# A change to a kernel

A Trainium2 kernel in raw Bass. Each change is traced through the code before it is run; then its result is given, and at the end why.

## The inputs

From the reference program:

~~~python
kernel_name = 'mk_decoder_preln_d1_seqx_r2_84d666'
~~~

The reference program's inputs, by name, type and shape:

~~~text
x: float32 [16, 100, 512]
ctx_1024: float32 [16, 722, 512]
L0_attn_WQ: float32 [512, 2048]
L0_attn_bQ: float32 [2048]
L0_attn_WK: float32 [512, 512]
L0_attn_bK: float32 [512]
L0_attn_WV: float32 [512, 2048]
L0_attn_bV: float32 [2048]
L0_attn_WO: float32 [512, 512]
L0_attn_bO: float32 [512]
L0_attn_sink_scalars: float32 [64]
L0_attn_v_nulls: float32 [64, 32]
L0_xattn_Wq: float32 [512, 512]
L0_xattn_bq: float32 [512]
L0_xattn_Wk: float32 [512, 512]
L0_xattn_bk: float32 [512]
L0_xattn_Wv: float32 [512, 512]
L0_xattn_bv: float32 [512]
L0_xattn_Wo: float32 [512, 512]
L0_xattn_bo: float32 [512]
L0_ffn_w_freq_real: float32 [512, 512]
L0_ffn_w_freq_imag: float32 [512, 512]
L0_ffn_bias: float32 [512]
~~~

## The kernel

This version passes the check below. Parts that the changes do not touch are left out, as marked.

~~~python
from contextlib import ExitStack
import numpy as np
import concourse.bass as bass
import concourse.mybir as mybir
F32 = mybir.dt.float32
F32R = mybir.dt.float32r
ALU = mybir.AluOpType
ACT = mybir.ActivationFunctionType
AX = mybir.AxisListType
B, T, D, KV = 16, 100, 512, 722
DH, NH, NBR = 32, 16, 4
CC = D // 128
BRANCHES = [(16, 0), (128, 16), (128, 0), (256, 144)]
LIVE = [br for br, (high, low) in enumerate(BRANCHES) if low < T]
NL = len(LIVE)
assert LIVE == list(range(NL)) and NL == NBR - 1
TOPK = 32
SCALE = DH ** -0.5
LN_EPS = 1e-5
RMS_EPS = float(np.finfo(np.float32).eps)
REMOVED = -3.0e38
# ... lines 22 to 26 left out
    def count(self, per, k):
        n = self.const * per + k
        return n if self.reg is None else self.reg * (self.factor * per) + n
def need(eng, sem, value):
    if not isinstance(value, int) or value > 0:
        eng.wait_ge(sem, value)
def settle(eng):
    eng.nop(nofuse=True)
class Order:
    def __init__(self, eng, sem):
        self.eng, self.sem, self.n = eng, sem, 0
    def mark(self, ins):
        ins.then_inc(self.sem, 1)
        self.n += 1
        return self.n
    def after(self, n):
        self.eng.wait_ge(self.sem, n)
# ... lines 44 to 52 left out
def row_stats(dve, order, x, stats, mv, done):
    order.after(order.mark(dve.bn_stats(stats, x)))
    order.after(order.mark(dve.bn_aggr(mv, stats)))
    dve.tensor_scalar(mv[:, 1:2], mv[:, 1:2], LN_EPS, None, ALU.add).then_inc(done, 1)
def spectral_program(nc, A, M):
    FOLDS = ("pp", "mp", "pm", "mm")
    even, pairs, odd = slice(0, D // 2 + 1), slice(1, D // 2), slice(D // 2 + 1, D)
    with ExitStack() as ctx:
        sb = lambda n, s, d=F32: ctx.enter_context(nc.sbuf_tensor("sp_" + n, s, d))
        sem = lambda n: ctx.enter_context(nc.semaphore("sp_" + n))
        W = {n: sb("W" + n, [128, CC, D]) for n in FOLDS}
        Y = W["pp"]
        G, X = sb("G", [128, CC, D]), sb("X", [128, CC, D])
        signs = sb("signs", [128, CC, 4, 2])
        acc = ctx.enter_context(nc.psum_tensor("sp_acc", [128, 2 * CC, 512], F32))
        signs_in, order_sem = sem("signs_in"), sem("order")
# ... lines 69 to 72 left out
        def _(sp):
            sp.dma_start(signs[:, :, :, :], A["fold_signs"]).then_inc(signs_in, 16)
            for c in range(CC):
                rows = slice(128 * c, 128 * c + 128)
                for n in FOLDS:
                    sp.dma_start(W[n][:, c, :], A["W" + n][rows, :]).then_inc(loaded[c], 16)
                sp.dma_start(G[:, c, :], A["dft"][rows, :]).then_inc(loaded[c], 16)
        @block.vector
        def _(dve):
            order = Order(dve, order_sem)
            dve.wait_ge(signs_in, 16)
            for c in range(CC):
                dve.wait_ge(loaded[c], 16 * (len(FOLDS) + 1))
                done = {0: order.mark(dve.tensor_scalar(Y[:, c, even], Y[:, c, even], signs[:, c, 0, 0:1], None,
                                                        ALU.mult))}
                for f in (1, 2, 3):
                    for kind in range(2):
                        cols = odd if kind else (even if FOLDS[f] == "pm" else pairs)
                        if kind in done:
                            order.after(done[kind])
                        done[kind] = order.mark(dve.scalar_tensor_tensor(
                            Y[:, c, cols], W[FOLDS[f]][:, c, cols], signs[:, c, f, kind:kind + 1], Y[:, c, cols],
                            ALU.mult, ALU.add))
                order.after(order.n)
# ... lines 97 to 114 left out
        def _(act):
            for c in range(CC):
                act.wait_ge(x_mm, c + 1)
                act.activation(X[:, c, :], acc[:, c, :], ACT.Copy).then_inc(x_ready, 1)
            for c in range(CC):
                act.wait_ge(m_mm, c + 1)
                act.activation(M[:, c, :], acc[:, CC + c, :], ACT.Copy, scale=1.0 / D).then_inc(m_ready, 1)
def self_program(nc, A, x1_dram):
    NQ = NL * D
    NQK = NQ + D
    QB = NQK // D
# ... lines 126 to 132 stand in the diff
        sb = lambda n, s, d=F32: ctx.enter_context(nc.sbuf_tensor("sa_" + n, s, d))
        ps = lambda n, s: ctx.enter_context(nc.psum_tensor("sa_" + n, s, F32))
        sem = lambda n: ctx.enter_context(nc.semaphore("sa_" + n))
        heads = lambda t, n: t.rearrange("p (h d) -> p h d", h=n)
        WqkH, WqkL = sb("WqkH", [128, CC, NQK], F32R), sb("WqkL", [128, CC, NQK], F32R)
        WvH, WvL = sb("WvH", [128, CC, SV * D], F32R), sb("WvL", [128, CC, SV * D], F32R)
        Wv, WO = sb("Wv", [128, CC, (NBR - SV) * D]), sb("WO", [128, CC, D])
        ident = sb("ident", [128, 128])
        cos, sin = sb("cos", [T, DH // 2]), sb("sin", [T, DH // 2])
        bias_qk, bias_o = sb("bias_qk", [T, NQK]), sb("bias_o", [T, D])
        bv3, vn3, es3, k3, r3, cb = (sb(n, [128, CC]) for n in ("bv3", "vn3", "es3", "k3", "r3", "cb"))
        bvl = sb("bvl", [128, NL, CC])
        xin, xn, xres, x1 = (sb(n, [T, D]) for n in ("xin", "xn", "xres", "x1"))
        stats, mv, rstd = sb("stats", [T, 6]), sb("mv", [T, 2]), sb("rstd", [T, 1])
        xT = sb("xT", [128, CC, T])
        xTh, xTl = sb("xTh", [128, CC, T], F32R), sb("xTl", [128, CC, T], F32R)
# ... lines 149 to 160 stand in the diff
        setup_in, null_in = sem("setup_in"), sem("null_in")
        dve_order, pool_order = sem("dve_order"), sem("pool_order")
        staged = [sem(f"staged{r}") for r in range(RING)]
        hi_made, lo_made = sem("hi_made"), sem("lo_made")
        sink_steps, null_weights, null_values = sem("sink_steps"), sem("null_weights"), sem("null_values")
        xn_ready, xres_ready = sem("xn_ready"), sem("xres_ready")
        var_ready, rstd_ready, ss_ready, norm_ready = (sem(n) for n in ("var_ready", "rstd_ready", "ss_ready", "norm_ready"))
        xT_mm, xT_hi, xT_copy, xT_lo, sum_ready = (sem(n) for n in ("xT_mm", "xT_hi", "xT_copy", "xT_lo", "sum_ready"))
        v3_mm, out3_ready = sem("v3_mm"), sem("out3_ready")
        qk_mm, qk_ready, sq_ready, roped = sem("qk_mm"), sem("qk_ready"), sem("sq_ready"), sem("roped")
# ... lines 171 to 178 stand in the diff
        UNITS += [(A["WV"], piece(n), WvH, WvL, c, piece(n)) for c in range(CC) for n in range(SV)]
        stage = [E[:, :, :, :].rearrange("p h n q -> p (h n q)")[:, piece(u)] for u in range(RING)]
        sinks0, tanh0, exp0 = (qk[0:1, 64 * n:64 * n + NH * NL] for n in range(3))
        SETUP = [
            (WO[:, :, :], A["WO"].rearrange("(c p) o -> p c o", p=128)),
            (ident[:, :], A["ident"]), (cos[:, :], A["cos"]), (sin[:, :], A["sin"]),
            (bias_qk[:, 0:NQ], A["bQ"][0:1, 0:NQ].broadcast_to((T, NQ))),
            (bias_qk[:, NQ:NQK], A["bK"][0:1, :].broadcast_to((T, D))),
            (bias_o[:, :], A["bO"][0:1, :].broadcast_to((T, D))),
            (bv3[:, :], A["bV_cols"][:, NL * CC:]),
            (vn3[:, :], A["v_nulls_cols"][:, NL * CC:]),
# ... lines 190 to 200 stand in the diff
            body(At(0), cur=True, prev=False, nxt=True)
            body(At(1), cur=True, prev=True, nxt=True)
            with eng.Fori(2, B - 1) as i:
                body(At(0, i), cur=True, prev=True, nxt=True)
            body(At(B - 1), cur=True, prev=True, nxt=False)
            body(At(B), cur=False, prev=True, nxt=False)
        def batch_of(dram, b, n):
            i = b.const + n if b.reg is None else b.reg + (b.const + n)
            return dram[bass.ds(i, 1)].rearrange("o t d -> (o t) d")
        @block.sync
        def _(sp):
# ... lines 212 to 216 left out
            def body(b, cur, prev, nxt):
                if nxt:
                    need(sp, xn_ready, b.count(1, 1))
                    sp.dma_start(xin[:, :], batch_of(A["x"], b, 1)).then_inc(x_in, 16)
                if prev:
                    need(sp, x1_ready, b.count(1, -1))
                    sp.dma_start(xres[:, :], batch_of(A["x"], b, -1)).then_inc(xres_in, 16)
                    sp.wait_ge(x1_ready, b.count(1, 0))
                    sp.dma_start(batch_of(x1_dram, b, -1), x1[:, :]).then_inc(x1_out, 16)
            each_batch(sp, body)
            sp.wait_ge(x1_out, 16 * B)
        @block.gpsimd
        def _(pool):
            for t, a in SETUP:
                pool.dma_start(t, a).then_inc(setup_in, 16)
            pool.wait_ge(null_weights, 1)
# ... lines 233 to 240 stand in the diff
            one = pool.to_reg(1.0)
            def body(b, cur, prev, nxt):
                bn = b.next()
                if nxt:
                    pool.wait_ge(var_ready, bn.count(1, 1))
                    pool.tensor_tensor(rstd[:, :], mv[:, 1:2], minus_half[:, 0:1], ALU.pow).then_inc(rstd_ready, 1)
                if prev:
                    pool.wait_ge(xres_in, b.count(16, 0))
                    pool.tensor_tensor(xres[:, :], xres[:, :], bias_o[:, :], ALU.add).then_inc(xres_ready, 1)
                for g in range(QB + 1):
                    if cur and g < NH // 4:
                        pool.wait_ge(e_ready, b.count(NH, 4 * g + 4))
                        order.mark(pool.tensor_tensor(step[:, :], minus_half[0:1, 0:1], minus_half[0:1, 0:1], ALU.mult))
                        for br in LIVE:
                            high, low = BRANCHES[br]
                            part = E[0:T, 4 * g:4 * g + 4, br, :]
                            windows = [(-low, 1)] + ([(high - 1, -1)] if high < T else [])
                            for base, sign in windows:
                                order.after(order.n)
                                ins = pool.affine_select(
                                    out=part, in_=part, compare_op=ALU.is_ge, fill=one, base=base,
                                    pattern=[[0, 4], [sign, T]], channel_multiplier=-sign)
                                if (g, br, sign) == (NH // 4 - 1, LIVE[-1], windows[-1][1]):
                                    ins.then_inc(masked, 1)
                                else:
                                    order.mark(ins)
                    if nxt and g:
                        part = ss[:, NH * (g - 1):NH * g]
                        pool.wait_ge(ss_ready, bn.count(QB, g))
                        pool.tensor_tensor(part, part, minus_half[:, 0:NH], ALU.pow).then_inc(norm_ready, 1)
                order.finish()
            each_batch(pool, body)
        @block.scalar
        def _(act):
            for u, (_, _, high, _, c, to) in enumerate(UNITS):
                act.wait_ge(staged[u % RING], 16 * (u // RING + 1))
                act.activation(high[:, c, to], stage[u % RING], ACT.Copy).then_inc(hi_made, 1)
# ... lines 278 to 282 left out
            act.activation(es3[:, :], r3[:, :], ACT.Exp).then_inc(sink_steps, 1)
            act.wait_ge(sink_steps, 4)
            act.wait_ge(lo_made, len(UNITS))
            for br in range(NL):
                w = exp0[:, NH * br:NH * br + NH].unsqueeze(2).broadcast_to((1, NH, T))
                last = act.activation(E[0:1, :, br, :], w, ACT.Copy)
            last.then_inc(null_weights, 1)
# ... lines 290 to 302 stand in the diff
                                       ACT.Copy).then_inc(hT_hi, 1)
                if nxt:
                    act.wait_ge(xT_mm, bn.count(1, 1))
                    act.activation(xTh[:, :, :], heads(pt[:, 0:CC * T], CC), ACT.Copy).then_inc(xT_hi, 1)
                for g in range(QB + 1):
                    if cur and g < NH // 4:
                        for h in range(4 * g, 4 * g + 4):
                            act.wait_ge(s_mm, b.count(NH, h + 1))
                            act.activation(E[0:T, h, :, :], heads(pq[0:T, h % 4, 0:NL * T], NL), ACT.Exp).then_inc(e_ready, 1)
                    if nxt and g:
                        n = g - 1
                        if n == 0:
                            need(act, hT_mm, bn.count(QC // 4, 0))
                        act.wait_ge(qk_ready, bn.count(QB, g))
                        act.activation(rq[:, D * n:D * n + D], qk[:, D * n:D * n + D], ACT.Square).then_inc(sq_ready, 1)
            each_batch(act, body)
        @block.vector
        def _(dve):
            for u, (_, _, high, low, c, to) in enumerate(UNITS):
                dve.wait_ge(hi_made, u + 1)
                dve.tensor_tensor(low[:, c, to], stage[u % RING], high[:, c, to].bitcast(F32),
                                  ALU.subtract).then_inc(lo_made, 1)
# ... lines 325 to 338 stand in the diff
            dve.wait_ge(sink_steps, 4)
            then(dve.tensor_tensor(k3[:, :], es3[:, :], vn3[:, :], ALU.mult))
            then(dve.scalar_tensor_tensor(k3[:, :], bv3[:, :], float(T), k3[:, :], ALU.mult, ALU.add))
            then(dve.tensor_scalar(r3[:, :], es3[:, :], float(T), float(NBR), ALU.add, ALU.mult))
            then(dve.reciprocal(r3[:, :], r3[:, :]))
            order.finish()
            half = DH // 2
            qk3, rq3 = heads(qk[:, :], HEADS), heads(rq[:, :], HEADS)
            even, odd = qk3[:, :, 0:DH:2], qk3[:, :, 1:DH:2]
            first, second = rq3[:, :, 0:half], rq3[:, :, half:DH]
            t3 = heads(tmp[:, 0:HEADS * half], HEADS)
            cos3, sin3 = (t[:, :].unsqueeze(1).broadcast_to((T, HEADS, DH // 2)) for t in (cos, sin))
            def body(b, cur, prev, nxt):
                bn = b.next()
# ... lines 353 to 363 stand in the diff
                    dve.tensor_scalar(xn[:, :], xin[:, :], mv[:, 0:1], rstd[:, :],
                                      ALU.subtract, ALU.mult).then_inc(xn_ready, 1)
                if cur:
                    for g in range(QC // 4):
                        dve.wait_ge(hT_hi, b.count(QC // 4, g + 1))
                        dve.tensor_tensor(qkTl[:, 4 * g:4 * g + 4, :], heads(pp[:, qk_bank(g), 0:4 * T], 4),
                                          qkTh[:, 4 * g:4 * g + 4, :].bitcast(F32), ALU.subtract).then_inc(hT_lo, 1)
                if prev:
                    need(dve, x1_out, b.count(16, -16))
                    dve.wait_ge(xres_ready, b.count(1, 0))
                    dve.wait_ge(y_mm, b.count(1, 0))
                    dve.tensor_tensor(x1[:, :], pw[0:T, :], xres[:, :], ALU.add).then_inc(x1_ready, 1)
                if nxt:
                    dve.wait_ge(xT_hi, bn.count(1, 1))
                    dve.tensor_copy(xT[:, :, :], heads(pt[:, 0:CC * T], CC)).then_inc(xT_copy, 1)
                    dve.wait_ge(xT_copy, bn.count(1, 1))
                    dve.tensor_tensor(xTl[:, :, :], xT[:, :, :], xTh[:, :, :].bitcast(F32), ALU.subtract).then_inc(xT_lo, 1)
                    for n in range(QB + 1):
                        if n < QB:
                            dve.wait_ge(qk_mm, bn.count(QB, n + 1))
                            dve.tensor_tensor(qk[:, D * n:D * n + D], pp[0:T, qk_bank(n), :],
                                              bias_qk[:, D * n:D * n + D], ALU.add).then_inc(qk_ready, 1)
                        if n:
                            part = ss[:, NH * (n - 1):NH * n]
                            dve.wait_ge(sq_ready, bn.count(QB, n))
                            ins = dve.tensor_reduce(part, rq3[:, NH * (n - 1):NH * n, :], AX.X, ALU.add)
                            if n <= NL:
                                then(ins)
                                ins = dve.tensor_scalar(part, part, 1.0 / DH, RMS_EPS, ALU.mult, ALU.add)
# ... lines 393 to 398 stand in the diff
                    order.mark(dve.tensor_tensor(first, even, cos3, ALU.mult))
                    then(dve.tensor_tensor(second, even, sin3, ALU.mult))
                    then(dve.tensor_tensor(first, first, t3, ALU.subtract))
                    then(dve.tensor_tensor(t3, odd, cos3, ALU.mult))
                    dve.tensor_tensor(second, second, t3, ALU.add).then_inc(roped, 1)
                if cur:
                    dve.wait_ge(v3_mm, b.count(1, 1))
# ... lines 406 to 428 stand in the diff
        def _(pe):
            pe.wait_ge(lo_made, CC * QB)
            def body(b, cur, prev, nxt):
                bn = b.next()
                for br in range(NL):
                    if cur:
                        if br < 2:
                            pe.wait_ge(qk_ready, b.count(QB, QB - br))
                        else:
                            pe.wait_ge(v_ready, b.count(NL, br - 1))
                        if not prev and br == 0:
                            pe.wait_ge(lo_made, len(UNITS))
                        for c in range(CC):
                            if br < SV:
                                last = split3(pe, pp[0:T, v_bank(br), :], xTh[:, c, :], xTl[:, c, :],
                                              WvH[:, c, piece(br)], WvL[:, c, piece(br)], c == 0, c == CC - 1)
                            else:
# ... lines 446 to 456 stand in the diff
                        if g < 2:
                            pe.wait_ge(v_ready, b.count(NL, 2 + g))
                        else:
                            pe.wait_ge(hT_lo, b.count(QC // 4, g - 1))
                        for i in range(4):
                            last = pe.transpose(pp[:, qk_bank(g), T * i:T * i + T],
# ... lines 463 to 475 stand in the diff
                if cur:
                    pe.wait_ge(hT_lo, b.count(QC // 4, QC // 4))
                for n in range(QB):
# ... lines 479 to 485 stand in the diff
                            q = lambda t: t[rows, g:NL * 4:4, :]
                            k = lambda t: t[rows, NL * 4 + g, :]
                            split3(pe, heads(pq[0:T, h % 4, 0:NL * T], NL), k(qkTh), k(qkTl), q(qkTh), q(qkTl),
                                   True, True).then_inc(s_mm, 1)
                    if nxt:
                        if n == 0:
                            pe.wait_ge(xT_lo, bn.count(1, 1))
                        if n < 2:
                            need(pe, hT_lo, b.count(QC // 4, 3 + n))
                        else:
                            pe.wait_ge(qk_ready, bn.count(QB, n - 1))
                        cols = slice(D * n, D * n + D)
                        for c in range(CC):
                            last = split3(pe, pp[0:T, qk_bank(n), :], xTh[:, c, :], xTl[:, c, :],
                                          WqkH[:, c, cols], WqkL[:, c, cols], c == 0, c == CC - 1)
                        last.then_inc(qk_mm, 1)
                if cur:
                    pe.wait_ge(sum_ready, b.count(1, 1))
                    need(pe, x1_ready, b.count(1, 0))
                    for o in range(CC):
                        for c in range(CC):
                            last = pe.matmul(pw[:, o:o + 1], Wv[:, c, NQ - SV * D + 128 * o:NQ - SV * D + 128 * o + 128],
                                             xsum[:, c:c + 1], start=c == 0, stop=c == CC - 1)
                    last.then_inc(v3_mm, 1)
                if cur:
                    pe.wait_ge(v_ready, b.count(NL, NL))
# ... lines 512 to 523 stand in the diff
    def __init__(self, i):
        self.i = i
        self.rest = i == 12
        self.g, self.t = divmod(i, 3)
        self.rows = 4 * self.REST if self.rest else 128
        self.dims = 128 if self.rest else 2 * DH
    def blocks(self):
        if self.rest:
            return [(DH * g, slice(self.REST * g, self.REST * (g + 1)), 3 * DH, g, slice(T - self.REST, T))
                    for g in range(4)]
        out = []
        for n in range(2):
            h = self.t + n
            lo, hi = max(128 * self.t, T * h), min(128 * self.t + 128, T * h + T)
            out.append((DH * n, slice(lo - 128 * self.t, hi - 128 * self.t), DH * h, self.g, slice(lo - T * h, hi - T * h)))
        return out
def cross_program(nc, A, M, x1_dram, out_dram):
    NT = 13
    STEPS = [[Tile(i) for i in range(NT)][2 * s:2 * s + 2] for s in range(7)]
    TILES = [t for s in STEPS for t in s]
    KC = 6
# ... lines 545 to 548 left out
    RING = 4
    SLICES = [(half, kind, n) for half in range(2) for kind, n in
              [("K", g) for g in range(4)] + [("V", 3 * half + k) for k in range(3)]]
# ... lines 552 to 554 left out
    with ExitStack() as ctx:
        sb = lambda n, s, d=F32: ctx.enter_context(nc.sbuf_tensor("ca_" + n, s, d))
        ps = lambda n, s: ctx.enter_context(nc.psum_tensor("ca_" + n, s, F32))
        sem = lambda n: ctx.enter_context(nc.semaphore("ca_" + n))
# ... lines 559 to 561 left out
        ident = sb("ident", [128, 128])
# ... lines 563 to 571 left out
        V = [sb(f"V{p}", [128, KC, D]) for p in range(2)]
# ... lines 573 to 575 left out
        S = [sb(f"S{r}", [128, KV]) for r in range(RING)]
        E = [sb(f"E{r}", [128, KV]) for r in range(RING)]
# ... lines 578 to 582 left out
        ctxT = sb("ctxT", [128, CC, T])
# ... lines 584 to 606 left out
        y_mm, x2_ready, x2f_ready, f_mm, out_ready = (sem(n) for n in ("y_mm", "x2_ready", "x2f_ready", "f_mm", "out_ready"))
        SETUP = [(WqT[:, :, :], A["WqT"].rearrange("(c p) o -> p c o", p=128)),
                 (WoT[:, :, :], A["WoT"].rearrange("(c p) o -> p c o", p=128)),
                 (ident[:, :], A["ident"]), (tail_keys[:, :], A["tail_keys"]),
                 (bq[:, :], A["xbq"]), (bk[:, :], A["xbk"]), (bv[:, :], A["xbv"]),
                 (bias_o[:, :], A["xbo"][0:1, :].broadcast_to((T, D))),
                 (bias_f[:, :], A["ffn_bias"][0:1, :].broadcast_to((T, D)))]
        WSPLIT = [(A["WkT"], WkH, WkL, c) for c in range(CC)] + [(A["WvT"], WvH, WvL, c) for c in range(CC)]
# ... lines 615 to 631 left out
        def tiles_at(s, b, par, tiles, prev, nxt):
            nb, np_ = b.next(1), 1 - par
            pb = b.next(-1)
            cur = [(b, par, t) for t in STEPS[s]] if tiles else []
# ... lines 636 to 643 left out
            return cur, last, coming
# ... lines 645 to 654 left out
        def _(sp):
            for t, a in SETUP:
                sp.dma_start(t, a).then_inc(setup_in, 16)
            for u, (w, _, _, c) in enumerate(WSPLIT):
                sp.dma_start(E[u % 4][:, 0:D] if u < 4 else S[u % 4][:, 0:D], w[128 * c:128 * c + 128, :]).then_inc(w_in, 16)
            def load_context(b, half):
                k0, kn = HALVES[half]
                i = b.const + 1 if b.reg is None else b.reg * b.factor + (b.const + 1)
                for piece in range(2):
                    need(sp, ctx_hi, b.next().count(4, 2 * half + piece))
                    need(sp, ctx_lo, b.next().count(4, 2 * half + piece))
                    src = A["ctxT"][bass.ds(i, 1), 256 * piece:256 * piece + 256, k0:k0 + kn]
                    sp.dma_start(raw[:, :, 0:kn], src.rearrange("o (c p) k -> p (o c) k", p=128)).then_inc(ctx_in, 16)
            def body(b, par, tiles, prev, nxt):
                if nxt:
                    load_context(b, 0)
                    need(sp, xn1_ready, b.count(1, 1))
                    need(sp, xb_ready, b.count(1, 1))
# ... lines 673 to 681 left out
        def _(pool):
            for t in (QH[:, :, :], QL[:, :, :], RH[:, :], RL[:, :]):
                pool.memset(t.bitcast(F32), 0.0).then_inc(zeroed, 1)
            order = Order(pool, pool_order)
            order.mark(pool.memset(minus_half[:, :], -0.5))
            order.finish()
            def key_low(bn, pn, n):
# ... lines 689 to 692 left out
                pool.tensor_tensor(KL[pn][:, g, k0:k0 + kn], K32[:, 0:kn],
                                   KH[pn][:, g, k0:k0 + kn].bitcast(F32), ALU.subtract).then_inc(k_lo, 1)
            def context_low(bn, piece):
                kn, cs = HALVES[piece // 2][1], slice(2 * (piece % 2), 2 * (piece % 2) + 2)
                if piece % 2 == 0:
                    need(pool, kv_mm, bn.count(NSL, 7 * (piece // 2)))
                pool.wait_ge(ctx_hi, bn.count(4, piece + 1))
                pool.tensor_tensor(cL[:, cs, 0:kn], raw[:, :, 0:kn], cH[:, cs, 0:kn].bitcast(F32),
                                   ALU.subtract).then_inc(ctx_lo, 1)
            def body(b, par, tiles, prev, nxt):
                bn, pn = b.next(), 1 - par
                for s in range(7):
                    cur, last, coming = tiles_at(s, b, par, tiles, prev, nxt)
                    for tb, tp, t in last:
                        r = ring(t, tp)
                        pool.wait_ge(f_ready, tb.count(NT, t.i + 1))
                        pool.tensor_tensor(E[r][0:t.rows, :], E[r][0:t.rows, :], S[r][0:t.rows, :],
                                           ALU.subtract).then_inc(p_ready, 1)
# ... lines 711 to 713 left out
                    if s == 3 and prev:
                        pool.wait_ge(xn2_ready, b.count(1, 0))
                        pool.tensor_tensor(x2[:, :], x2[:, :], bias_f[:, :], ALU.add).then_inc(x2f_ready, 1)
                    if s == 4 and nxt:
# ... lines 718 to 720 left out
                        pool.tensor_tensor(xb[pn][:, :], xin[:, :], bias_o[:, :], ALU.add).then_inc(xb_ready, 1)
# ... lines 722 to 726 left out
                order.finish()
            each_batch(pool, body)
        @block.tensor
        def _(pe):
# ... lines 731 to 737 left out
            def project(bn, pn, n):
# ... lines 739 to 742 left out
                need(pe, kv_out, bn.count(NSL, n - 1))
                for c in range(CC):
                    if kind == "K":
                        cols = slice(128 * k, 128 * k + 128)
                        last = split3(pe, pF[:, n % 2, 0:kn], WkH[:, c, cols], WkL[:, c, cols],
                                      cH[:, c, 0:kn], cL[:, c, 0:kn], c == 0, c == CC - 1)
                    else:
                        keys = slice(KEY0[k] - k0, KEY0[k] - k0 + 128)
# ... lines 751 to 753 left out
            def transposed(x, done):
                for c in range(CC):
                    last = pe.transpose(pX[:, T * c:T * c + T], x[:, 128 * c:128 * c + 128], ident[0:T, 0:T])
                last.then_inc(done, 1)
            def score(tb, tp, t):
# ... lines 759 to 762 left out
                need(pe, s_ready, tb.count(NT, t.i))
                parts = [(slice(0, 512 - SPLIT), slice(SPLIT, 512)), (slice(512 - SPLIT, KV), slice(512, KV + SPLIT))]
                for keys, cols in parts:
                    out = pS[0:t.rows, cols]
                    if t.rest:
                        for g in range(4):
                            rows = slice(t.rows * g, t.rows * g + t.rows)
                            last = split3(pe, out, RH[:, rows], RL[:, rows], KH[tp][:, g, keys], KL[tp][:, g, keys],
                                          g == 0, g == 3)
                    else:
                        rows = slice(128 * t.t, 128 * t.t + 128)
# ... lines 774 to 776 left out
            def weights_T(tb, tp, t):
                pe.wait_ge(p_ready, tb.count(NT, t.i + 1))
                need(pe, pt_ready, tb.count(NT, t.i))
                settle(pe)
                for k in range(KC):
                    last = pe.transpose(pT[:, 128 * k:128 * k + t.rows],
                                        E[ring(t, tp)][0:t.rows, KEY0[k]:KEY0[k] + 128], ident[0:t.rows, 0:t.rows])
# ... lines 784 to 800 left out
            def output_T(tb, tp, t):
                pe.wait_ge(o_ready, tb.count(NT, t.i + 1))
                settle(pe)
                pe.transpose(pO[0:t.dims, 256:256 + t.rows], On[0:t.rows, 0:t.dims],
                             ident[0:t.rows, 0:t.rows]).then_inc(ot_mm, 1)
            def body(b, par, tiles, prev, nxt):
                bn = b.next()
                for s in range(7):
                    cur, last, coming = tiles_at(s, b, par, tiles, prev, nxt)
                    if s == 1 and prev:
                        pe.wait_ge(ot_ready, b.count(NT, 0))
                        for c in range(CC):
                            ins = pe.matmul(pX[0:T, :], ctxT[:, c, :], WoT[:, c, :], start=c == 0, stop=c == CC - 1)
                        ins.then_inc(y_mm, 1)
# ... lines 815 to 817 left out
                    if s == 4 and prev:
                        pe.wait_ge(x2T_ready, b.count(1, 0))
                        for c in range(CC):
                            ins = pe.matmul(pX[0:T, :], xT[:, c, :], M[:, c, :], start=c == 0, stop=c == CC - 1)
                        ins.then_inc(f_mm, 1)
# ... lines 823 to 850 left out
                    if s == 5 and nxt:
                        pe.wait_ge(x1T_ready, bn.count(1, 1))
                        for o in range(CC):
                            for c in range(CC):
                                ins = pe.matmul(pX[:, T * o:T * o + T], WqT[:, c, 128 * o:128 * o + 128], xT[:, c, :],
                                                start=c == 0, stop=c == CC - 1)
                        ins.then_inc(q_mm, 1)
# ... lines 858 to 861 left out
        def _(act):
            for u, (_, wh, _, c) in enumerate(WSPLIT):
                src = E[u % 4] if u < 4 else S[u % 4]
                act.wait_ge(w_in, 16 * len(WSPLIT))
                act.activation(wh[:, c, :], src[:, 0:D], ACT.Copy).then_inc(w_hi, 1)
# ... lines 867 to 869 left out
            def context_high(bn, piece):
# ... lines 871 to 874 left out
                act.activation(cH[:, cs, 0:kn], raw[:, :, 0:kn], ACT.Copy).then_inc(ctx_hi, 1)
            def keep(bn, pn, n):
                half, kind, k = SLICES[n]
                act.wait_ge(kv_mm, bn.count(NSL, n + 1))
                if kind == "V":
                    scale = tail_keys[:, 0:1] if k == KC - 1 else 1.0
                    act.activation(V[pn][:, k, :], pF[:, n % 2, :], ACT.Copy, scale=scale).then_inc(kv_out, 1)
# ... lines 882 to 888 left out
                act.activation(KH[pn][:, k, k0:k0 + kn], K32[:, 0:kn], ACT.Copy).then_inc(k_hi, 1)
# ... lines 890 to 904 left out
            def keep_scores(tb, tp, t):
# ... lines 906 to 908 left out
                act.activation(S[ring(t, tp)][0:t.rows, :], scores[0:t.rows, :], ACT.Copy).then_inc(s_ready, 1)
            def keep_weights_T(tb, tp, t):
                need(act, o_mm, tb.count(NT, t.i))
                act.wait_ge(pt_mm, tb.count(NT, t.i + 1))
                act.activation(PT[:, :, 0:t.rows], chunks(pT[:, 0:KC * 128], KC)[:, :, 0:t.rows],
                               ACT.Copy).then_inc(pt_ready, 1)
# ... lines 915 to 921 left out
            def place_output(tb, tp, t):
# ... lines 923 to 925 left out
                for p, cols, to, g, q in t.blocks():
                    ins = act.activation(ctxT[to:to + DH, g, q], pO[p:p + DH, 256 + cols.start:256 + cols.stop], ACT.Copy)
                ins.then_inc(ot_ready, 1)
            def body(b, par, tiles, prev, nxt):
                bn, pn = b.next(), 1 - par
                for s in range(7):
                    cur, last, coming = tiles_at(s, b, par, tiles, prev, nxt)
                    for x in last:
                        exps_left(*x)
                    if s == 6 and nxt:
# ... lines 936 to 941 left out
                        for h in range(4):
                            rows = slice(DH * h, DH * h + DH)
                            act.activation(QH[rows, :, T * h:T * h + T], xT[rows, :, :], ACT.Copy).then_inc(q_hi, 1)
                        act.activation(chunks(RH[3 * DH:128, :], 4)[:, :, 0:REST], xT[3 * DH:128, :, T - REST:T],
                                       ACT.Copy).then_inc(q_hi, 1)
                    for x in cur:
                        exps(*x)
                    if s == 3 and prev:
                        act.wait_ge(x2T_mm, b.count(1, 0))
                        act.activation(xT[:, :, :], chunks(pX[:, 0:CC * T], CC), ACT.Copy).then_inc(x2T_ready, 1)
# ... lines 952 to 967 left out
                    if s == 5 and nxt:
                        act.wait_ge(x1T_mm, bn.count(1, 1))
                        act.activation(xT[:, :, :], chunks(pX[:, 0:CC * T], CC), ACT.Copy).then_inc(x1T_ready, 1)
# ... lines 971 to 988 left out
        def _(dve):
            order = Order(dve, dve_order)
            dve.wait_ge(setup_in, 16 * len(SETUP))
            dve.tensor_copy(xT[:, :, :], bv[:, :].unsqueeze(2).broadcast_to((128, CC, T))).then_inc(zeroed, 1)
            for u, (_, wh, wl, c) in enumerate(WSPLIT):
                src = E[u % 4] if u < 4 else S[u % 4]
                dve.wait_ge(w_hi, u + 1)
                dve.tensor_tensor(wl[:, c, :], src[:, 0:D], wh[:, c, :].bitcast(F32), ALU.subtract).then_inc(w_lo, 1)
            dve.wait_ge(bias_mm, 1)
            dve.tensor_tensor(bias_o[:, :], pX[0:T, :], bias_o[:, :], ALU.add).then_inc(bias_ready, 1)
            def body(b, par, tiles, prev, nxt):
                bn, pb = b.next(), b.next(-1)
                for s in range(7):
                    cur, last, coming = tiles_at(s, b, par, tiles, prev, nxt)
# ... lines 1003 to 1011 left out
                    for tb, tp, t in cur:
                        r, rows = ring(t, tp), slice(0, t.rows)
                        order.after(n_of[t.i])
                        dve.tensor_scalar(shift[rows, r:r + 1], top[r][rows, 0:1], -SCALE, None,
                                          ALU.mult).then_inc(shift_ready, 1)
                    for k in range(TOPK // 8):
# ... lines 1018 to 1023 left out
                        for tb, tp, t in cur:
# ... lines 1025 to 1031 left out
                            ins = dve.match_replace(w[rows, :], eight, (w if k else S[r])[rows, :], REMOVED)
                            if k == TOPK // 8 - 1:
                                ins.then_inc(picked, 1)
                            else:
                                n_of[t.i] = order.mark(ins)
                        if k == 0:
                            for tb, tp, t in last:
                                r, rows = ring(t, tp), slice(0, t.rows)
                                dve.wait_ge(z_ready, tb.count(NT, t.i + 1))
                                dve.reciprocal(rZ[rows, r:r + 1], Z[rows, r:r + 1]).then_inc(rz_ready, 1)
# ... lines 1042 to 1046 left out
                        if k == 1 and s == 4 and prev:
                            dve.wait_ge(f_mm, b.count(1, 0))
                            dve.wait_ge(x2f_ready, b.count(1, 0))
                            dve.tensor_tensor(x2[:, :], pX[0:T, :], x2[:, :], ALU.add).then_inc(out_ready, 1)
                        if k == 1 and s == 6 and nxt:
                            for h in range(4):
                                rows, cols = slice(DH * h, DH * h + DH), slice(T * h, T * h + T)
                                dve.wait_ge(q_hi, bn.count(5, h + 1))
                                dve.tensor_tensor(QL[rows, :, cols], xT[rows, :, :], QH[rows, :, cols].bitcast(F32),
                                                  ALU.subtract).then_inc(q_lo, 1)
                            dve.wait_ge(q_hi, bn.count(5, 5))
                            dve.tensor_tensor(chunks(RL[3 * DH:128, :], 4)[:, :, 0:REST], xT[3 * DH:128, :, T - REST:T],
                                              chunks(RH[3 * DH:128, :], 4)[:, :, 0:REST].bitcast(F32),
                                              ALU.subtract).then_inc(q_lo, 1)
                        if k == 2 and s == 1 and prev:
                            dve.wait_ge(y_mm, b.count(1, 0))
                            dve.wait_ge(xb_ready, b.count(1, 0))
                            dve.wait_ge(x2_free, b.count(16, 0))
                            dve.tensor_tensor(x2[:, :], pX[0:T, :], xb[1 - par][:, :], ALU.add).then_inc(x2_ready, 1)
                            dve.wait_ge(x2_ready, b.count(1, 0))
                            settle(dve)
                        if k == 2 and s == 2 and prev:
                            need(dve, x1T_mm, b.count(1, 1) if nxt or tiles else b.count(1, 0))
                            dve.wait_ge(rstd2_ready, b.count(1, 0))
                            dve.tensor_scalar(xn[:, :], x2[:, :], mv[:, 0:1], rstd[:, :],
                                              ALU.subtract, ALU.mult).then_inc(xn2_ready, 1)
                        if k == 2 and s == 4 and nxt:
                            need(dve, x2T_mm, b.count(1, 0))
                            dve.wait_ge(rstd1_ready, bn.count(1, 1))
                            dve.tensor_scalar(xn[:, :], xin[:, :], mv[:, 0:1], rstd[:, :],
                                              ALU.subtract, ALU.mult).then_inc(xn1_ready, 1)
                order.finish()
            each_batch(dve, body)
def program(nc, A, out):
    x1_dram = nc.dram_tensor("x1_scratch", (B, T, D), F32, kind="Internal").ap()
    self_program(nc, A, x1_dram)
    with nc.sbuf_tensor("spectral_M", [128, CC, D], F32) as M:
        spectral_program(nc, A, M)
        cross_program(nc, A, M, x1_dram, out)
def kernel(**inputs):
# ... lines 1087 to 1127 left out
    A = {k: nc.dram_tensor("in_" + k, v.shape, F32, kind="ExternalInput").ap() for k, v in arrays.items()}
# ... lines 1129 to 1132 left out
~~~

## The check

Each version is built for the chip and then run in the instruction-level simulator with its race detector on. The run must end, and the outputs must be finite and agree with the reference within bounds. A version can fail by a data race, a semaphore race, a deadlock, NaN or inf, wrong values, a read of memory that it has not written, or a refusal by the build. The simulator fills memory that was never written with NaN and refuses most reads of bytes that still belong to an earlier tile.

## Change 1, to the kernel above

~~~diff
--- before.py
+++ after.py
@@ -126,7 +126,7 @@
     HEADS = NQK // DH
     QC = NQK // 128
     HK = 4
-    PV = HK * NL * (DH + 1)
+    CAP = HK * NL
     RING = NH * NL * T // D
     SV = 2
     with ExitStack() as ctx:
@@ -149,12 +149,13 @@
         xsum, out3 = sb("xsum", [128, CC]), sb("out3", [128, CC])
         qk, rq, ss = sb("qk", [T, NQK]), sb("rq", [T, NQK]), sb("ss", [T, HEADS])
         minus_half, step = sb("minus_half", [T, HEADS]), sb("step", [1, 1])
-        tmp = sb("tmp", [T, NQ])
+        tmp = sb("tmp", [T, HEADS * DH // 2])
         qkTh, qkTl = sb("qkTh", [128, QC, T], F32R), sb("qkTl", [128, QC, T], F32R)
         E = sb("E", [128, NH, NL, T])
-        V = sb("V", [T + 1, NH, NL, DH + 1])
-        rden = sb("rden", [T, NH * NL])
-        ctxr, ctxT = sb("ctxr", [T, D]), sb("ctxT", [128, CC, T])
+        V = sb("V", [T + 1, NL, D])
+        pick = sb("pick", [T + 1, 64 + DH])
+        rden, rb = sb("rden", [128, T]), sb("rb", [128, NL, CC * T])
+        ctxT = rb[:, 0, :].rearrange("p (c q) -> p c q", c=CC)
         pp, pq = ps("pp", [128, 2, 512]), ps("pq", [128, 4, 512])
         pt, pw = ps("pt", [128, 512]), ps("pw", [128, 512])
         x_in, xres_in, x1_out = sem("x_in"), sem("xres_in"), sem("x1_out")
@@ -171,8 +172,9 @@
         v_mm, v_ready = sem("v_mm"), sem("v_ready")
         hT_mm, hT_hi, hT_lo = sem("hT_mm"), sem("hT_hi"), sem("hT_lo")
         s_mm, e_ready, masked = sem("s_mm"), sem("e_ready"), sem("masked")
-        pv_mm, pv_used, ctx_ready = sem("pv_mm"), sem("pv_used"), sem("ctx_ready")
-        cT_mm, cT_ready, y_mm, x1_ready = sem("cT_mm"), sem("cT_ready"), sem("y_mm"), sem("x1_ready")
+        den_mm, rden_ready, rb_mm, rb_ready = sem("den_mm"), sem("rden_ready"), sem("rb_mm"), sem("rb_ready")
+        num_mm, num_used, ctx_ready = sem("num_mm"), sem("num_used"), sem("ctx_ready")
+        pick_ready, y_mm, x1_ready = sem("pick_ready"), sem("y_mm"), sem("x1_ready")
         piece = lambda n: slice(D * n, D * n + D)
         UNITS = [(A["WQ"] if n < NL else A["WK"], piece(n if n < NL else 0), WqkH, WqkL, c, piece(n))
                  for c in range(CC) for n in range(QB)]
@@ -190,11 +192,16 @@
             (es3[:, :], A["sinks_cols"][:, NL * CC:]),
             (sinks0, A["sinks"][0:1, 0:NL * NH]),
             (rq[0:1, 0:NQ], A["v_nulls"][0:1, 0:NQ]),
-            (tmp[0:1, 0:NQ], A["bV"][0:1, 0:NQ]),
+            (qk[0:1, D:D + NQ], A["bV"][0:1, 0:NQ]),
         ]
         SETUP += [(bvl[:, n, :], A["bV_cols"][:, CC * n:CC * n + CC]) for n in range(NL)]
         SETUP += [(Wv[:, c, :], A["WV"][128 * c:128 * c + 128, SV * D:]) for c in range(CC)]
         v_bank, qk_bank = (lambda br: br % 2), (lambda n: (n + 1) % 2)
+        def picker(c):
+            return pick[:, 64:64 + DH] if c == 0 else pick[:, DH - 1 - c:2 * DH - 1 - c]
+        def spread(c):
+            return ident[:, c:128:DH].unsqueeze(2).broadcast_to((128, 4, DH))
+        rb_bank = [pq[:, 3, T:T + CC * T], pt[:, 0:CC * T], pw[:, 0:CC * T]]
         block = ctx.enter_context(nc.Block())
         def each_batch(eng, body):
             body(At(-1), cur=False, prev=False, nxt=True)
@@ -233,8 +240,8 @@
             pool.dma_start(E[T:T + 1, :, :, :].rearrange("p h n q -> p (h n q)"),
                            E[0:1, :, :, :].rearrange("p h n q -> p (h n q)")).then_inc(null_in, 16)
             pool.wait_ge(null_values, 1)
-            pool.dma_start(V[T:T + 1, :, :, :].rearrange("p h n d -> p (h n d)"),
-                           V[0:1, :, :, :].rearrange("p h n d -> p (h n d)")).then_inc(null_in, 16)
+            pool.dma_start(V[T:T + 1, :, :].rearrange("p n d -> p (n d)"),
+                           V[0:1, :, :].rearrange("p n d -> p (n d)")).then_inc(null_in, 16)
             order = Order(pool, pool_order)
             order.mark(pool.memset(minus_half[:, :], -0.5))
             order.finish()
@@ -290,13 +297,19 @@
             def body(b, cur, prev, nxt):
                 bn = b.next()
                 if cur:
-                    need(act, pv_mm, b.count(1, 0))
+                    need(act, num_mm, b.count(HK, 0))
                     if not prev:
                         act.wait_ge(null_in, 32)
-                    for br in range(NL):
+                for br in range(NL):
+                    if cur:
                         act.wait_ge(v_mm, b.count(NL, br + 1))
-                        act.activation(V[0:T, :, br, 0:DH], heads(pp[0:T, v_bank(br), :], NH),
-                                       ACT.Copy).then_inc(v_ready, 1)
+                        act.activation(V[0:T, br, :], pp[0:T, v_bank(br), :], ACT.Copy).then_inc(v_ready, 1)
+                    if br == 0 and prev:
+                        need(act, y_mm, b.count(1, -1))
+                        for n in range(NL):
+                            act.wait_ge(rb_mm, b.count(NL, n + 1 - NL))
+                            act.activation(rb[:, n, :], rb_bank[n], ACT.Copy).then_inc(rb_ready, 1)
+                if cur:
                     for g in range(QC // 4):
                         act.wait_ge(hT_mm, b.count(QC // 4, g + 1))
                         act.activation(qkTh[:, 4 * g:4 * g + 4, :], heads(pp[:, qk_bank(g), 0:4 * T], 4),
@@ -325,14 +338,12 @@
             order = Order(dve, dve_order)
             then = lambda ins: order.after(order.mark(ins))
             dve.wait_ge(setup_in, 16 * len(SETUP))
-            then(dve.memset(V[:, :, :, :], 1.0))
-            for br in range(NL):
-                last = dve.tensor_tensor(V[0:1, :, br, 0:DH], heads(rq[0:1, D * br:D * br + D], NH),
-                                         heads(tmp[0:1, D * br:D * br + D], NH), ALU.subtract)
-                if br < NL - 1:
-                    order.mark(last)
-            order.after(order.n)
-            last.then_inc(null_values, 1)
+            dve.tensor_tensor(V[0:1, :, :].rearrange("p n d -> p (n d)"), rq[0:1, 0:NQ], qk[0:1, D:D + NQ],
+                              ALU.subtract).then_inc(null_values, 1)
+            then(dve.memset(pick[:, 0:64 + CAP], 0.0))
+            order.mark(dve.memset(pick[:, DH - 1:DH], float(NBR)))
+            order.mark(dve.memset(pick[:, 64:65], float(NBR)))
+            dve.memset(pick[:, 64 + CAP:64 + DH], float(NBR)).then_inc(pick_ready, 1)
             then(dve.tensor_tensor(cb[:, :], bvl[:, 0, :], bvl[:, 1, :], ALU.add))
             then(dve.tensor_tensor(cb[:, :], cb[:, :], bvl[:, 2, :], ALU.add))
             then(dve.tensor_scalar(cb[:, :], cb[:, :], 1.0 / NBR, None, ALU.mult))
@@ -353,11 +364,6 @@
                 if nxt:
                     dve.wait_ge(x_in, bn.count(16, 16))
                     row_stats(dve, order, xin[:, :], stats[:, :], mv[:, :], var_ready)
-                if prev:
-                    dve.wait_ge(cT_mm, b.count(1, 0))
-                    dve.wait_ge(out3_ready, b.count(1, 0))
-                    dve.tensor_tensor(ctxT[:, :, :], heads(pt[:, 0:CC * T], CC),
-                                      out3[:, :].unsqueeze(2).broadcast_to((128, CC, T)), ALU.add).then_inc(cT_ready, 1)
                 if nxt:
                     need(dve, xT_mm, b.count(1, 1))
                     dve.wait_ge(rstd_ready, bn.count(1, 1))
@@ -393,6 +399,10 @@
                             ins.then_inc(ss_ready, 1)
                     need(dve, v3_mm, b.count(1, 1))
                     dve.tensor_reduce(xsum[:, :], xT[:, :, :], AX.X, ALU.add).then_inc(sum_ready, 1)
+                if cur:
+                    dve.wait_ge(den_mm, b.count(HK, HK))
+                    dve.reciprocal(rden[:, :], pq[:, 3, 0:T]).then_inc(rden_ready, 1)
+                if nxt:
                     dve.wait_ge(norm_ready, bn.count(QB, QB))
                     then(dve.tensor_tensor(qk3, qk3, ss[:, :].unsqueeze(2).broadcast_to((T, HEADS, DH)), ALU.mult))
                     order.mark(dve.tensor_tensor(t3, odd, sin3, ALU.mult))
@@ -406,23 +416,17 @@
                     then(dve.tensor_tensor(out3[:, :], pw[:, 0:CC], k3[:, :], ALU.add))
                     then(dve.tensor_tensor(out3[:, :], out3[:, :], r3[:, :], ALU.mult))
                     dve.tensor_tensor(out3[:, :], out3[:, :], cb[:, :], ALU.add).then_inc(out3_ready, 1)
-                    dve.wait_ge(roped, b.count(1, 1))
-                    dve.wait_ge(pv_mm, b.count(1, 1))
-                    pv = pq[0:T, :, 0:PV].rearrange("p k (n d) -> p k n d", d=DH + 1)
-                    then(dve.tensor_scalar(rden[:, :].rearrange("p (k n) -> p k n", k=4), pv[:, :, :, DH],
-                                           float(NBR), None, ALU.mult))
-                    then(dve.reciprocal(rden[:, :], rden[:, :]))
-                    t4 = tmp[:, :].rearrange("p (k n d) -> p k n d", k=4, d=DH)
-                    n4 = HK * NL
-                    for k in range(4):
-                        ins = dve.tensor_tensor(t4[:, k], pv[:, k, :, 0:DH],
-                                                rden[:, n4 * k:n4 * k + n4].unsqueeze(2).broadcast_to((T, n4, DH)), ALU.mult)
-                        ins.then_inc(pv_used, 1)
-                    dve.wait_ge(pv_used, b.count(4, 4))
-                    t5 = tmp[:, :].rearrange("p (h n d) -> p n h d", h=NH, n=NL)
-                    c3 = heads(ctxr[:, :], NH)
-                    then(dve.tensor_tensor(c3, t5[:, 0], t5[:, 1], ALU.add))
-                    dve.tensor_tensor(c3, c3, t5[:, 2], ALU.add).then_inc(ctx_ready, 1)
+                    dve.wait_ge(num_mm, b.count(HK, HK))
+                    for n in range(NL):
+                        dve.wait_ge(rb_ready, b.count(NL, n + 1))
+                        dve.tensor_tensor(rb[:, n, :], pq[:, n, 0:CC * T], rb[:, n, :], ALU.mult).then_inc(num_used, 1)
+                    dve.wait_ge(num_used, b.count(NL, 2))
+                    order.mark(dve.tensor_tensor(rb[:, 0, :], rb[:, 0, :], rb[:, 1, :], ALU.add))
+                    third = rb[:, 2, :].rearrange("p (c q) -> p c q", c=CC)
+                    dve.wait_ge(out3_ready, b.count(1, 1))
+                    dve.wait_ge(num_used, b.count(NL, 3))
+                    then(dve.tensor_tensor(third, third, out3[:, :].unsqueeze(2).broadcast_to((128, CC, T)), ALU.add))
+                    dve.tensor_tensor(rb[:, 0, :], rb[:, 0, :], rb[:, 2, :], ALU.add).then_inc(ctx_ready, 1)
                 order.finish()
             each_batch(dve, body)
         @block.tensor
@@ -446,11 +450,14 @@
                                 last = pe.matmul(pp[0:T, v_bank(br), :], xT[:, c, :], Wv[:, c, piece(br - SV)],
                                                  start=c == 0, stop=c == CC - 1)
                         last.then_inc(v_mm, 1)
-                    if br == 1 and prev:
-                        pe.wait_ge(ctx_ready, b.count(1, 0))
-                        for c in range(CC):
-                            last = pe.transpose(pt[:, T * c:T * c + T], ctxr[:, 128 * c:128 * c + 128], ident[0:T, 0:T])
-                        last.then_inc(cT_mm, 1)
+                    if br == 0 and prev:
+                        pe.wait_ge(rden_ready, b.count(1, 0))
+                        pe.wait_ge(out3_ready, b.count(1, 0))
+                        for n in range(NL):
+                            for g in range(CC):
+                                last = pe.matmul(rb_bank[n][:, T * g:T * g + T], spread(NL * g + n), rden[:, :],
+                                                 start=True, stop=True)
+                            last.then_inc(rb_mm, 1)
                 if cur:
                     pe.wait_ge(roped, b.count(1, 1))
                     for g in range(QC // 4):
@@ -463,13 +470,14 @@
                                                 rq[:, 128 * (4 * g + i):128 * (4 * g + i) + 128], ident[0:T, 0:T])
                         last.then_inc(hT_mm, 1)
                 if prev:
-                    pe.wait_ge(cT_ready, b.count(1, 0))
+                    pe.wait_ge(rb_ready, b.count(NL, 0))
+                    pe.wait_ge(ctx_ready, b.count(1, 0))
                     for c in range(CC):
                         last = pe.matmul(pw[0:T, :], ctxT[:, c, :], WO[:, c, :], start=c == 0, stop=c == CC - 1)
                     last.then_inc(y_mm, 1)
                 if nxt:
                     pe.wait_ge(xn_ready, bn.count(1, 1))
-                    need(pe, cT_ready, b.count(1, 0))
+                    need(pe, rb_ready, b.count(NL, 0))
                     for c in range(CC):
                         last = pe.transpose(pt[:, T * c:T * c + T], xn[:, 128 * c:128 * c + 128], ident[0:T, 0:T])
                     last.then_inc(xT_mm, 1)
@@ -479,7 +487,7 @@
                     if cur:
                         for h in range(4 * n, 4 * n + 4):
                             if h < 4:
-                                need(pe, pv_used, b.count(4, 0))
+                                need(pe, num_used, b.count(NL, 0))
                             else:
                                 pe.wait_ge(e_ready, b.count(NH, h - 3))
                             rows, g = slice(DH * (h % 4), DH * (h % 4) + DH), h // 4
@@ -512,12 +520,23 @@
                     pe.wait_ge(masked, b.count(1, 1))
                     if not prev:
                         pe.wait_ge(null_in, 32)
-                    for h in range(NH):
-                        for br in range(NL):
-                            at = ((h % HK) * NL + br) * (DH + 1)
-                            last = pe.matmul(pq[0:T, h // HK, at:at + DH + 1], E[0:T + 1, h, br, :], V[:, h, br, :],
+                        pe.wait_ge(pick_ready, 1)
+                    for c in range(CAP):
+                        g, n = divmod(c, NL)
+                        for k in range(HK):
+                            last = pe.matmul(pq[DH * k:DH * k + DH, 3, 0:T], picker(c), E[0:T + 1, HK * g + k, n, :],
+                                             start=c == 0, stop=c == CAP - 1)
+                            if c == CAP - 1:
+                                last.then_inc(den_mm, 1)
+                    for c in range(CAP):
+                        g, n = divmod(c, NL)
+                        for k in range(HK):
+                            h = HK * g + k
+                            last = pe.matmul(pq[DH * k:DH * k + DH, n, T * g:T * g + T],
+                                             V[0:T + 1, n, DH * h:DH * h + DH], E[0:T + 1, h, n, :],
                                              start=True, stop=True)
-                    last.then_inc(pv_mm, 1)
+                            if c == CAP - 1:
+                                last.then_inc(num_mm, 1)
             each_batch(pe, body)
 class Tile:
     REST = 4 * T - 3 * 128
~~~

### Trace

1. The diff, hunk by hunk. Sizes: T=100, NL=3, HK=4, CC=4, QB=4, HEADS=64, DH=32.
 - `PV` goes and `CAP` = 12 comes.
 - Buffers: `tmp` [100,1024]; `V` [101,3,512]; new `pick` [101,96]; `rden` [128,100]; `rb` [128,3,400]; `ctxT` is a view of `rb[:,0,:]`; `ctxr` goes.
 - Semaphores: `pv_*` and `cT_*` go; `den_mm`, `rden_ready`, `rb_mm`, `rb_ready`, `num_mm`, `num_used` and `pick_ready` come.
 - The setup row of `bV` moves to `qk[0:1,512:2048]`. `picker`, `spread` and `rb_bank` (pq bank 3 cols 100..499, `pt`, `pw`) are new.
 - Pool: the V null-row DMA is reshaped.
 - ACT: V copies are plain; three rb copies follow br 0.
 - DVE: setup of V row 0 and `pick`; the cT block goes; a reciprocal is added before rope; the tail is new.
 - PE: rb matmuls after br 0, new waits before y and xT, scores wait on `num_used`, den and num matmuls at the end.

2. Space and shapes. Old bytes per partition: tmp 6144 + V 6336 + rden 192 + ctxr 2048 + ctxT 1600 = 16320. New: 4096 + 6144 + 384 + 400 + 4800 = 15824. It shrinks. `t3` uses `tmp[:, 0:HEADS * half]` = 1024 columns, exactly the new width.

3. Setup of V. DVE waits `setup_in` for all of SETUP, then writes V[0:1] from rq and qk columns 512..2047. The sink rows are at qk columns 0..47, 64..111 and 128..175, so nothing overlaps. Pool waits `null_values` 1 and copies row 0 to row 100, all 1536 columns. ACT overwrites row 0 only after `null_in` 32. Is any byte of V unwritten without the memset? Rows 0..99 come from three copies of 512 columns, row 100 from the DMA. None is missing.

4. `pick`. Columns 0..75 become 0 and are waited for; then 31, 64 and 76..95 become 4.0. `picker(0)` = columns 64..95: index 0 is 4, 1..11 are 0, 12..31 are 4. `picker(5)` = 26..57: column 31 falls at index 5. `picker(11)` = 20..51: index 11; column 64 is never reached. Only the last memset carries `pick_ready`; the two before it are on the same VectorE queue, which the Trainium skill's PSUM page calls strict FIFO, so the increment comes after them. PE waits `pick_ready` in its first cur body.

5. Denominators. For c=0..11 and k=0..3, `pq[32k:32k+32, 3, 0:100]` accumulates pick.T @ E over 101 rows. Row 32k+c gets 4·sum for head 4g+k, branch n, c=3g+n; rows 12..31 repeat c=0. Could interleaved groups clear one another? `start=c == 0` is set once per k, and each k is its own 32-partition quadrant. The Trainium skill's PSUM page says that clears act per bank × quadrant and that groups in different quadrants are independent. All 128 rows are written and positive, so the reciprocal is finite and the later zeros times `rden` give no NaN.

6. `spread(3g+n)` is ident columns c, c+32, c+64, c+96, each repeated 32 times. The product gives out[32k+d,q] = rden[32k+c,q], the right head. Is a stationary of shape (128,4,32) with a zero step legal? It is 128 columns from 128 partitions, with partitions in dim 0 and later steps along the partition. No printed line shows the builder's rank check on this operand, so a small doubt is left. Outputs are 100 columns each: bank 3 ends at 500, `pt` and `pw` at 400, all inside one bank.

7. Numerators. `pq[32k.., n, 100g..]` = V[:, n, 32h..].T @ E[:,h,n,:], h=4g+k. With partition 32k+d and chunk g the feature is 128g+32k+d, which is the layout of `WO` and `out3`. Each matmul starts and stops alone; clearing bits leaves the other columns' data. Values match: num/(4·den) summed over n, plus out3.

8. Counts, body b=1. PE br 0 waits `qk_ready` 8, issues v_mm 4, then waits `rden_ready` 1 and `out3_ready` 1. DVE supplied both in body 0, before its `rb_ready` wait. ACT in body 1 waits `num_mm` 4, `v_mm` 4, copies V, skips `y_mm` (0), and waits `rb_mm` 1, 2, 3. DVE, still in body 0, waits `rb_ready` 1, 2, 3. Is there a cycle? `qk_ready` 8 was made in DVE body 0's nxt part, ahead of DVE's `rb_ready` waits in that body. ACT finished body 0 with no wait on DVE's tail. So it advances.

9. Does the reciprocal inside DVE body b block? It waits `den_mm` 4b+4. PE needs `sum_ready`, `x1_ready`, `v_ready` and `masked` first. `sum_ready` and `x1_ready` are issued earlier in DVE's order. Pool's g=3 mask needs `e_ready` and, before it, norm steps with `ss_ready` up to 3, which DVE issued before the reciprocal. Roping for b+1 follows and only delays. Last batch: body(15) has nxt False, and the reciprocal is under `if cur`; body(16) runs rb and y through `prev`. A middle b=7: `num_used` 21 for the scores, `y_mm` 6 for ACT; both are met.

10. Bank reuse.
 - `pt`: the rb matmuls overwrite xT's transposes. PE had waited `xT_lo`, which follows DVE's xT copy, which follows `xT_hi`. The next transposes wait `rb_ready` 3b.
 - `pw`: `out3_ready` follows DVE's read of `pw[:, 0:CC]`; y waits `rb_ready` 3b before overwriting.
 - pq bank 3: PE writes rb only after `rden_ready`, so DVE's read is over. Scores wait `num_used` 3b, and each `num_used` comes after its `rb_ready`, so ACT's bank-3 read is over too.
 - Concurrent engines: during DVE's reciprocal in bank 3, PE's num matmuls are in banks 0..2; while DVE multiplies banks 0..2, ACT reads bank 3, `pt`, `pw`. No shared bank.
 - `pp`: br 2 still waits `v_ready`, and hT waits 2+g.

11. SBUF hazards. ACT rewrites `rb` after `y_mm` b-1, and that y waited `ctx_ready`, the final DVE add, so both PE and DVE reads of the older batch are done. `rden` is rewritten after `den_mm`, which PE issues after its rb matmuls. V is rewritten after `num_mm` 4b; matmuls complete in program order by the Trainium skill's TensorE page, so the last four increments cover all 48.

12. DVE read-after-write. The skill's VectorE page warns that drain does not make this safe, so each pair needs a wait. Sum rb0+rb1 waits `num_used` 3b+2. The out3 add waits `out3_ready` and `num_used` 3b+3. The last add follows `then(...)`, whose count also covers the marked first sum. `num_used` increments come in queue order from one engine, so a wait at 2 cannot be met by the wrong ones.

13. Removed waits. The tail's wait on `roped` is gone; `tmp` is now written only by rope, and its next write comes after rope's first `then(...)`, a wait whose count also covers the earlier read. The old `cT_mm` wait guarded `pt` and `ctxT`; steps 10 and 11 show the replacements. `xn` keeps its own `xT_mm` wait. PE's ident reads come after DVE work that waited all of `setup_in`.

14. Weighing. No race, cycle, unwritten read or wrong index was found. The riskiest new access is the rb matmul into `pt`, `pw` and bank 3, closed by `pe.wait_ge(out3_ready, b.count(1, 0))`, the earlier `xT_lo` wait, and `rden_ready`. The remaining doubt is the builder's acceptance of the broadcast stationary operand. The forecast is that the version passes.

Verdict before the run: it passes the check (chance of passing: 85 in 100).

### Result

The version was refused by the build.

~~~text
AssertionError: matmul: the stationary operand (lhsT) lowers to [[128, 128], [32, 4], [0, 32]], which must be a [K, M] pattern with exactly one free dimension (got 3 dims including the partition dim); slice or rearrange lhsT so its free dims merge (the compiler back end: "RHS AP can only have one free dimension")
  line 432, in self_program: @block.tensor
  line 540, in _: each_batch(pe, body)
  line 209, in each_batch: body(At(1), cur=True, prev=True, nxt=True)
  line 458, in body: last = pe.matmul(rb_bank[n][:, T * g:T * g + T], spread(NL * g + n), rden[:, :],
~~~

## Trying a fix

The build refuses the stationary operand of `pe.matmul(rb_bank[n]...)`. Its pattern `[[128, 128], [32, 4], [0, 32]]` has the partition dimension and two free ones: four `ident` columns 32 apart, each repeated 32 times. Steps 32 and 0 cannot merge, yet only one free dimension is allowed. Change 1 set this off with `spread`; step 6 took the shape for legal and left a doubt. The repair must deliver `rden[32k+c]` to rows 32k to 32k+31 through a [K, M] operand. Twelve stored 128-column selectors would add 6144 bytes per partition to a nearly full SBUF. One matmul per k with one repeated column needs none. The other new stationary operands, `picker(c)` and the `V` slice, already have one free dimension.

~~~diff
--- before.py
+++ after.py
@@ -200,6 +200,6 @@
         def picker(c):
             return pick[:, 64:64 + DH] if c == 0 else pick[:, DH - 1 - c:2 * DH - 1 - c]
-        def spread(c):
-            return ident[:, c:128:DH].unsqueeze(2).broadcast_to((128, 4, DH))
+        def spread(c, k):
+            return ident[:, DH * k + c:DH * k + c + 1].broadcast_to((128, DH))
         rb_bank = [pq[:, 3, T:T + CC * T], pt[:, 0:CC * T], pw[:, 0:CC * T]]
         block = ctx.enter_context(nc.Block())
@@ -307,6 +307,6 @@
                     if br == 0 and prev:
                         need(act, y_mm, b.count(1, -1))
+                        act.wait_ge(rb_mm, b.count(NL * HK, 0))
                         for n in range(NL):
-                            act.wait_ge(rb_mm, b.count(NL, n + 1 - NL))
                             act.activation(rb[:, n, :], rb_bank[n], ACT.Copy).then_inc(rb_ready, 1)
                 if cur:
@@ -456,7 +456,9 @@
                         for n in range(NL):
                             for g in range(CC):
-                                last = pe.matmul(rb_bank[n][:, T * g:T * g + T], spread(NL * g + n), rden[:, :],
-                                                 start=True, stop=True)
-                            last.then_inc(rb_mm, 1)
+                                for k in range(HK):
+                                    last = pe.matmul(rb_bank[n][DH * k:DH * k + DH, T * g:T * g + T],
+                                                     spread(NL * g + n, k), rden[:, :], start=True, stop=True)
+                                    if g == CC - 1:
+                                        last.then_inc(rb_mm, 1)
                 if cur:
                     pe.wait_ge(roped, b.count(1, 1))
~~~

Each selector now lowers to 128 partitions and one free dimension of 32 at step 0, and each product fills one quadrant. Every column tile increments `rb_mm` after its last matmul, so a batch brings 12, and ACT waits for all 12 before its copies. PE has no wait between them, so no cycle arises. SBUF use is unchanged. The main risk is a builder rule against a zero step; a fault further on may also have been hidden. Chance of passing: 77 in 100.

The patched version passed the check.

The patched version passes, so the builder accepts a stationary operand with one free dimension of step 0, and the counts hold; it was not run on a chip. The patch cures the fault and keeps the spread reciprocals. Its single wait on `rb_mm` stands before all three `rb` copies. That gives up the overlap of ACT's first copies with PE's later products, and no run shows that this is needed.

## Why change 1 failed

Without a DoubleRow perf mode, a matmul's stationary operand must lower to a [K, M] pattern with exactly one free dimension; the rule comes from the message. Here the two free dimensions, `[32, 4]` and `[0, 32]`, could merge only if the outer step equalled the inner step times its count, and 32 is not 0 times 32. Before the change the context was transposed from `ctxr[:, 128 * c:128 * c + 128]`, a plain slice with one free dimension, and no stationary operand in the printed lines of `self_program` was a broadcast.

On a chip. The build refuses this version, so no program exists and nothing reaches a chip.

The trace in hindsight. Step 6 went wrong. It wrote the operand out as (128,4,32) with a zero step, asked whether it was legal, and answered with the rule that partitions come from dim 0 and later dims step along the partition. That rule governs where an operand lies, not how many free dimensions a stationary operand may have. It then left "a small doubt", and step 14 forecast a pass over it. The zero step by itself was no obstacle, since the patched version keeps one.

The printed code gave cause for more doubt. The other stationary operands there, such as `ctxT[:, c, :]`, `V[0:T + 1, n, DH * h:DH * h + DH]` and the `picker(c)` slices, each have one free dimension.

Step 9 also made a slip in "before it, norm steps with `ss_ready` up to 3": Pool's g=1, 2 and 3 norm steps follow their masks, so before the g=3 mask only `ss_ready` for g=1 and 2 in that body is needed. The conclusion about order is unaffected.

To carry over. When a change gives a matmul a new stationary operand, above all one made from a strided slice plus a broadcast, write out its [step, count] pairs and check that the free dimensions merge into one, since the builder refuses more than one.
